# A change to a kernel

A Trainium2 kernel in raw Bass. Each change is traced through the code before it is run; then its result is given, and at the end why.

## The inputs

The reference program's inputs, by name, type and shape:

~~~text
x: float32 [8, 256, 256]
cond_64: float32 [8, 64]
fside_16xSxS_0: float32 [16, 256, 256]
mask_BxS_bk0: bool [8, 256]
L0_cond_wt: float32 [8, 256]
L0_cond_wg: float32 [8, 64]
L0_cond_w_gate: float32 [8, 256, 128]
L0_cond_w_up: float32 [8, 256, 128]
L0_cond_w_down: float32 [8, 128, 256]
L0_cond_sw_gate: float32 [256, 256]
L0_cond_sw_up: float32 [256, 256]
L0_cond_sw_down: float32 [256, 256]
L0_ffn_Wg: float32 [256, 8]
L0_ffn_bg: float32 [8]
L0_ffn_W1: float32 [8, 256, 512]
L0_ffn_b1: float32 [8, 512]
L0_ffn_W2: float32 [8, 512, 256]
L0_ffn_b2: float32 [8, 256]
L1_cond_g_in: float32 [256]
L1_cond_null_attn_bias: float32 [16]
L1_cond_Wq: float32 [256, 1024]
L1_cond_Wkv: float32 [256, 128]
L1_cond_Wo: float32 [1024, 256]
L1_cond_g_out: float32 [256]
L1_ffn_gate_w: float32 [16, 256]
L1_ffn_expert_bias: float32 [16]
L1_ffn_w1: float32 [16, 128, 256]
L1_ffn_b1: float32 [16, 128]
L1_ffn_w2: float32 [16, 256, 128]
L1_ffn_b2: float32 [16, 256]
L1_ffn_w3: float32 [16, 128, 256]
L1_ffn_b3: float32 [16, 128]
L1_ffn_sw1: float32 [256, 256]
L1_ffn_sb1: float32 [256]
L1_ffn_sw2: float32 [256, 256]
L1_ffn_sb2: float32 [256]
L1_ffn_sw3: float32 [256, 256]
L1_ffn_sb3: float32 [256]
~~~

## The kernel

This version passes the check below. Parts that the changes do not touch are left out, as marked.

~~~python
from contextlib import ExitStack
import concourse.bass as bass
from concourse import mybir
F32 = mybir.dt.float32
F16 = mybir.dt.float16
I32 = mybir.dt.int32
U32 = mybir.dt.uint32
U8 = mybir.dt.uint8
ALU = mybir.AluOpType
ACT = mybir.ActivationFunctionType
AX_X = mybir.AxisListType.X
P = 128
BATCH, SEQ, DIM = 8, 256, 256
TOKENS = BATCH * SEQ
# ... lines 15 to 23 left out
QT = SEQ // P
KEYS0, KEYS1 = 1 + P, 1 + SEQ
# ... lines 26 to 29 left out
KEYS = KEYS0 + KEYS1
# ... lines 31 to 47 left out
def wait(eng, sem, value):
    if not isinstance(value, int) or value > 0:
        eng.wait_ge(sem, value)
def steps(eng, n, body, lead, lag, first=RING, by=RING):
# ... lines 52 to 60 left out
def one(ap, i):
    return ap[:, bass.ds(i, 1), :].rearrange("p o n -> p (o n)")
class Ring:
    def __init__(self, sem, name, depth=RING, part_of=None):
# ... lines 65 to 73 left out
        self.before = list(ring.count)
# ... lines 75 to 77 left out
        self.after = list(ring.count)
# ... lines 79 to 118 left out
    def __init__(self, sem, name, kept, per_quad, x_of, hT, parts, w_in, w_out, b_in):
        self.x_of, self.hT, self.parts, self.w_in, self.w_out, self.b_in = x_of, hT, parts, w_in, w_out, b_in
        self.kept, self.per_quad = kept, per_quad
        self.h_mm = sem(f"{name}_h_mm")
        self.part_ready = sem(f"{name}_part_ready")
        self.h_leaky = sem(f"{name}_h_leaky") if b_in is None else None
        self.h_ready = sem(f"{name}_h_ready")
        self.y_mm = sem(f"{name}_y_mm")
        self.y_out = sem(f"{name}_y_out")
    def parts_after(self, i):
        return 2 * min(i + 1, KEPT) + max(0, i + 1 - KEPT)
    def gated_after(self, i):
        return self.parts_after(i) if self.b_in is None else 2 * KEPT + i + 1
class Route:
    def __init__(self, carve, region):
        self.lg, self.key, self.tmp, self.oh1, self.oh2, self.sc, self.pos, self.small = carve(region, [256] * 8)
        self.row_f, self.ends = self.small[:, 160:192], self.small[:, 112:128]
        self.both = region[:, 3 * 256:5 * 256].rearrange("p (c n) -> p c n", c=2)
class Attention:
    def __init__(self, sem, loads):
        self.loads = loads
        self.loaded = sem("c_loaded")
        self.pairs_loaded = sem("c_pairs_loaded")
        self.out_rstd = sem("c_out_rstd")
        self.x_biased = sem("c_x_biased")
        self.var_done = sem("c_var_done")
# ... lines 145 to 150 stand in the diff
        self.xn_ready = sem("c_xn_ready")
        self.xn_turned = sem("c_xn_turned")
        self.xnT_ready = sem("c_xnT_ready")
        self.kv_mm = sem("c_kv_mm")
        self.kT_ready = sem("c_kT_ready")
        self.v_ready = sem("c_v_ready")
        self.qr_mm = sem("c_qr_mm")
        self.qr_ready = sem("c_qr_ready")
        self.s_mm = sem("c_s_mm")
        self.mask_ready = sem("c_mask_ready")
        self.bm_ready = sem("c_bm_ready")
        self.score_ready = sem("c_score_ready")
        self.p_ready = sem("c_p_ready")
        self.rec_done = sem("c_rec_done")
        self.blocks_turned = sem("c_blocks_turned")
        self.blocks_stored = None
        self.blocks_loaded = None
        self.pv_mm = sem("c_pv_mm")
        self.o_ready = sem("c_o_ready")
        self.wo_mm = sem("c_wo_mm")
        self.out_raw = sem("c_out_raw")
        self.out_step = sem("c_out_step")
        self.z_step = sem("c_z_step")
        self.weighted = sem("c_weighted")
def build(nc, io):
    ctx = ExitStack()
    with ctx:
        def sb(name, shape, dt=F32):
            return ctx.enter_context(nc.sbuf_tensor(name, shape, dt))
        def sem(name):
            return ctx.enter_context(nc.semaphore(name))
# ... lines 182 to 187 left out
        x2 = sb("x2", [P, TT, DIM])
        acc = sb("acc", [P, TT, DIM])
# ... lines 190 to 197 left out
        a_xT = x2[:, :, :].rearrange("p t n -> p (t n)")
# ... lines 199 to 212 left out
        d_w13, d_w2, d_s13, d_s2, d_b13, d_b2, d_sb13, c_kT, _, d_wr = carve(
            region_bd, [8192, 4096, 1024, 512, 32, 4096, 4, KEYS1 + 1, 2 * P, DEEP * PAIR * 2 * KD * P])
# ... lines 215 to 253 left out
        (c_xn, c_xnT, c_qr, c_bm, c_sc, c_p, c_nullo, c_oT, c_mp, c_small, c_gat, c_v, c_rec) = carve(
            work, [512, 1024, 512, 4 * KEYS, 2 * KEYS, 4 * KEYS, DIM, 512, KEYS, 24, 1024, 2 * QT * DH, 4])
        c_gat = c_gat.rearrange("p (r c n) -> p r c n", r=QT, c=2)
        c_xn = c_xn.rearrange("p (i n) -> p i n", i=QT)
# ... lines 258 to 288 left out
        iota_p16 = sb("iota_p16", [P, P], F16)
        iota_t = sb("iota_t", [P, 48])
        iota_128 = sb("iota_128", [P, 48])
        token_id1 = sb("token_id1", [P, 2, TT])
        past_row = sb("past_row", [P, 48])
        rank8 = sb("rank8", [P, 16])
        not_first = sb("not_first", [P, 8, TT])
        ones_f = sb("ones_f", [P, P])
        a_wt = sb("a_wt", [P, KD, 8])
        b_wg = sb("b_wg", [P, KD, 8])
        b_bg = sb("b_bg", [P, 8])
        d_gw = sb("d_gw", [P, KD, 16])
        d_eb = sb("d_eb", [P, 16])
        condT = sb("condT", [64, BATCH])
        a_wgT = sb("a_wgT", [64, 8])
        cg = sb("cg", [64, BATCH, 8])
        lg_g = sb("lg_g", [P, BATCH, 8])
        g_in = sb("g_in", [P, KD])
        d_sb2 = sb("d_sb2", [P, DIM])
        g_out = sb("g_out", [P, DIM])
        nvb = sb("nvb", [P, DH])
        nv2 = sb("nv2", [P, 1])
        nk2 = sb("nk2", [P, 1])
        nullb = sb("nullb", [P, HEADS])
        mask8 = sb("mask8", [P, BATCH, SEQ], U8)
# ... lines 314 to 322 stand in the diff
        psHT = ctx.enter_context(nc.psum_tensor("psHT", [P, 2, 512], F32))
        psS = (psH, psHT)
        psY = ctx.enter_context(nc.psum_tensor("psY", [P, 512], F32))
        psL = ctx.enter_context(nc.psum_tensor("psL", [P, 512], F32))
        psM = ctx.enter_context(nc.psum_tensor("psM", [P, 512], F32))
        router_x = [b[:, 0:DIM].rearrange("p (k n) -> p k n", k=KD) for b in (psX, psY)]
        pair_x = [b.rearrange("p (i k n) -> p i k n", i=PAIR, k=KD) for b in (psX[:, :], psL[:, :], psHT[:, 0, :])]
        pair_h = [b.rearrange("p (i j n) -> p i j n", i=PAIR, j=2) for b in (psH[:, 0, :], psH[:, 1, :], psHT[:, 1, :])]
        pair_y = [b.rearrange("p (i n) -> p i n", i=PAIR) for b in (psY[:, :], psM[:, :])]
        ffn_x = [b[:, 0:DIM].rearrange("p (k n) -> p k n", k=KD) for b in (psX, psL)]
        ffn_h = [psH[:, 0, :], psH[:, 1, :], psHT[:, 0, :], psHT[:, 1, :]]
        quad_x = [b[:, 0:DIM].rearrange("p (k n) -> p k n", k=KD) for b in (psX, psY, psHT[:, 0, :], psHT[:, 1, :])]
        shared_y = [b[:, 0:DIM] for b in (psX, psY)]
        last_y = [b[:, 0:DIM] for b in (psX, psY, psL, psM)]
        ffn_y = [b[:, 0:DIM] for b in (psY, psM)]
        rows_x = psX[:, :].rearrange("p (k i n) -> p k i n", k=KD, i=QT)
        keys_x = psX[:, 0:SEQ]
        values_x = psX[:, SEQ:512].rearrange("p (i n) -> p i n", i=QT)
        y0_dram = nc.dram_tensor("y0_scratch", [TOKENS, DIM], F32, kind="Internal").ap()
        d_in = nc.dram_tensor("d_rows", [16 * TOKENS, ZROW], F32, kind="Internal").ap()
        blocks_dram = nc.dram_tensor("c_blocks", [4, 4, P, PIECE], F32, kind="Internal").ap()
        def by_tile(dram):
            return dram.rearrange("(t p) d -> t p d", p=P)
        def dram_tile(dram, t):
            return by_tile(dram)[bass.ds(t, 1), :, :].rearrange("o p d -> (o p) d")
# ... lines 348 to 357 left out
        def wait_slot_free(eng, use, s0, off):
            wait(eng, use.sems[off % RING], done_dmas(use, s0, off) - 16 * use.dmas)
# ... lines 360 to 391 left out
        fA = ffn("af", A.NT, 256, 1, "leaky", st=A,
                 w_in=lambda j, k, t: a_wr[:, t % (DEEP * PAIR), k * 2 * P + j * P:k * 2 * P + (j + 1) * P],
                 w_out=lambda j, e: one(a_down, e), b_in=None, b_out=None)
        fB = ffn("bf", B.NT, 512, 4, "gelu", st=B,
                 w_in=lambda j, k, r: b_w1[:, r, (k * 4 + j) * P:(k * 4 + j + 1) * P],
                 w_out=lambda j, e: b_w2[:, bass.ds(e, 1), j, :].rearrange("p o n -> p (o n)"),
                 b_in=lambda e: one(b_b1, e).unsqueeze(2).to_broadcast([P, 4, P]), b_out=lambda e: one(b_b2, e))
        fD = ffn("df", D.NT, 256, 1, "silu", st=D,
                 w_in=lambda j, k, t: d_wr[:, t % (DEEP * PAIR), k * 2 * P + j * P:k * 2 * P + (j + 1) * P],
                 w_out=lambda j, e: one(d_w2, e), b_in=lambda j, e: d_b13[:, j, bass.ds(e, 1)], b_out=lambda e: one(d_b2, e))
# ... lines 402 to 408 left out
        def d_x_of(k, q):
            both = acc[:, QUAD * q:QUAD * q + QUAD, :].rearrange("p t n -> p (t n)")
# ... lines 411 to 439 left out
        def pe_turn_tokens(pe, st, rows, t, banks, u):
            wait(pe, st.tokT_ready, t - len(banks) + 1)
# ... lines 442 to 452 left out
        def pe_router_quads(pe, st, w):
# ... lines 454 to 467 left out
            for q in range(quads + 1):
                if q < quads:
                    pe.wait_ge(x_chunk.sems[q], 16)
                for t in range(QUAD * q, min(QUAD * q + QUAD, TT)):
                    pe_turn_tokens(pe, st, acc[:, t, :], t, quad_x, t)
# ... lines 473 to 535 left out
        def pe_shared_out(pe, sh, q):
            pe.wait_ge(sh.h_ready, CHUNKS * (q + 1))
            for i in range(QUAD):
                t = QUAD * q + i
                wait(pe, sh.y_out, t - 1)
# ... lines 541 to 578 left out
        def pe_shared_rest_a(pe, sh):
# ... lines 580 to 585 left out
            def out(q):
                wait(pe, B.tokT_ready, turned_before[q])
# ... lines 588 to 604 left out
        def act_shared_keep(act, sh, i):
            c = i % CHUNKS
            act.wait_ge(sh.h_mm, i + 1)
            for n, bank in enumerate((psH, psHT)):
                part = sh.parts[:, i, n, :]
                if sh.b_in is None:
                    nc.scalar.copy(part, bank[:, c, :]).then_inc(sh.part_ready, 1)
                else:
                    nc.scalar.activation(part, bank[:, c, :], ACT.Identity, bias=sh.b_in[:, n * CHUNKS + c:n * CHUNKS + c + 1]
# ... lines 614 to 619 left out
        def act_shared_gate(act, sh, i):
# ... lines 621 to 623 left out
            nc.scalar.activation(sh.parts[:, i - KEPT, 0, :], psH[:, c, :], ACT.Silu, bias=sh.b_in[:, c:c + 1]).then_inc(sh.part_ready, 1)
        def act_shared_y(act, sh, q):
            for t in range(QUAD * q, QUAD * q + QUAD):
                act.wait_ge(sh.y_mm, t + 1)
                nc.scalar.copy(acc[:, t, :], shared_y[t % 2]).then_inc(sh.y_out, 1)
        def act_shared_rest_d(act, sh):
# ... lines 630 to 632 left out
            for own in range(SUMMED):
                for c in range(2):
                    t = TT - SUMMED + own
                    last = nc.scalar.activation(gate_diagonal(own, c), ident[:, :], ACT.Identity, scale=gates[:, c, t:t + 1])
            last.then_inc(sh.part_ready, 1)
        def act_shared_rest_a(act, sh):
            def turned(first, last):
                for t in range(first, last):
                    act.wait_ge(B.tok_turned, t + 1)
                    wait(act, B.logits_done, t - 1)
                    nc.scalar.copy(xrT[:, t % 2, :, :], router_x[t % 2]).then_inc(B.tokT_ready, 1)
# ... lines 644 to 676 left out
        def pe_ffn_pairs(pe, f):
            experts = Experts(pe, f)
            def turn(p):
                wait(pe, f.xT_ready, p - DEEP + 1)
# ... lines 681 to 685 left out
            def products_in(p):
                pe.wait_ge(f.xT_ready, p + 1)
                wait(pe, f.h_ready, p - DEEP + 1)
# ... lines 689 to 695 left out
            def products_out(p):
                pe.wait_ge(f.h_ready, p + 1)
                wait(pe, f.y_out, p - 1)
# ... lines 699 to 718 left out
        def pe_ffn_b(pe, f):
            experts = Experts(pe, f)
            def turn(s0, u):
                t = s0 + u
                pe.wait_ge(*rows_landed(f, s0, u))
                wait(pe, f.xT_ready, t - 1)
# ... lines 725 to 727 left out
            def body(s0, u):
                if live(s0, u + 1, f.n):
                    turn(s0, u + 1)
                if live(s0, u, f.n):
                    t = s0 + u
                    pe.wait_ge(f.xT_ready, t + 1)
                    wait(pe, f.h_pre, t - RING + 1)
# ... lines 735 to 740 left out
                if live(s0, u - 2, f.n):
# ... lines 742 to 744 left out
                    wait(pe, f.y_out, t - 1)
# ... lines 746 to 756 left out
        def act_router_quads(act, st):
            def logits(q):
# ... lines 759 to 761 left out
                nc.scalar.copy(logitsT[0:st.E, q % 2, :], psH[0:st.E, q % 2, :]).then_inc(logitsT_ready, 1)
            for t in range(TT):
                act.wait_ge(st.tok_turned, t + 1)
                nc.scalar.copy(a_xT[:, :, t * P:(t + 1) * P], quad_x[t % QUAD]).then_inc(st.tokT_ready, 1)
                if t >= QUAD and t % QUAD == QUAD - 1:
                    logits(t // QUAD - 1)
        def act_ffn_pairs(act, f):
# ... lines 769 to 772 left out
            def place_w(p):
                wait(act, f.h_mm, p - DEEP + 1)
                for t in f.tiles(p):
                    nc.scalar.copy(f.w_ring[:, t % (DEEP * PAIR), :], f.w_of(experts.of(t))).then_inc(f.w_ready, 1)
            def copy_x(p):
                n = len(f.tiles(p))
                act.wait_ge(f.turned, p + 1)
                wait(act, f.h_mm, p - DEEP + 1)
                nc.scalar.copy(xT[:, p % DEEP, 0:n, :, :], pair_x[p % DEEP][:, 0:n, :, :]).then_inc(f.xT_ready, 1)
            def gate(p):
                n = len(f.tiles(p))
                act.wait_ge(f.h_mm, p + 1)
                wait(act, f.y_mm, p - RING + 1)
                if f.kind == "leaky":
                    nc.scalar.mul(hT[:, p % RING, 0:n, :], pair_h[p % DEEP][:, 0:n, 0, :], 0.01).then_inc(f.h_pre, 1)
                else:
                    for t in f.tiles(p):
                        nc.scalar.activation(hT[:, p % RING, t % PAIR, :], pair_h[p % DEEP][:, t % PAIR, 0, :], ACT.Silu,
                                             bias=f.b_in(0, experts.of(t))).then_inc(f.h_pre, 1)
# ... lines 792 to 823 left out
        def act_ffn_b(act, f):
            experts = Experts(act, f)
            def copy_x(s0, o):
                t, h = s0 + o, o % 2
                act.wait_ge(f.turned, t + 1)
                wait(act, f.h_mm, t - 1)
                nc.scalar.copy(b_xT[:, h, :, :], ffn_x[h]).then_inc(f.xT_ready, 1)
# ... lines 831 to 846 left out
        def dve_ffn_b(dve, f):
            experts = Experts(dve, f)
            def body(s0, u):
                if live(s0, u, f.n):
# ... lines 851 to 853 left out
                    wait(dve, f.y_mm, t - RING + 1)
# ... lines 855 to 962 left out
        def dve_second_choice(dve, st, first):
# ... lines 964 to 970 left out
            v.tensor_tensor(sc, lg, w1[:, part].unsqueeze(2).to_broadcast([P, m, E]), ALU.subtract).then_inc(st.exp_wanted, 1)
        def dve_route(dve, st):
# ... lines 973 to 1010 left out
            done(v.tensor_tensor(base_e, end_e, nt_e, ALU.subtract))
# ... lines 1012 to 1021 left out
            done(v.tensor_tensor(slot_f, slot_f, st.rt.row_f, ALU.subtract))
# ... lines 1023 to 1061 left out
        def act_route(act, st):
            n = TT * st.E
            act.wait_ge(st.exp_wanted, 2)
            nc.scalar.activation(st.rt.sc[:, 0:n], st.rt.sc[:, 0:n], ACT.Exp, scale=0.5 if st is A else 0.2).then_inc(st.exp_done, 1)
        def act_experts(act, st):
            E = st.E
            act.wait_ge(st.known, 1)
            nc.scalar.activation(ramp[:, 0:E - 1], st.rt.ends[:, 0:E - 1], ACT.Relu, scale=-1.0 / P, bias=tile_col[:, 1:2], accum_out=ramp[:, 16:17])
            nc.scalar.activation(ramp[:, 8:8 + E - 1], st.rt.ends[:, 0:E - 1], ACT.Relu, scale=-1.0 / P, bias=tile_col[:, 0:1], accum_out=ramp[:, 17:18]
                                 ).then_inc(st.experts_known, 1)
            act.wait_ge(st.experts_known, 1)
            nc.scalar.activation(ramp[:, 18:19], ramp[:, 17:18], ACT.Identity, scale=-1.0, bias=ramp[:, 16:17]).then_inc(st.experts_known, 1)
        def act_expert_row(act, st):
            act.wait_ge(st.experts_known, 3)
            nc.scalar.copy(tile_expert[0:1, 0:st.NT], psX[0:1, 0:st.NT]).then_inc(st.experts_known, 1)
        def act_rows(act, st):
            act.wait_ge(st.known, 2)
            for q in range(FIRST_ROWS // QUAD):
                quad = eq_row[:, QUAD * q:QUAD * q + QUAD, :]
                for k in range(QUAD * q, QUAD * q + QUAD):
                    last = nc.scalar.activation(eq_row[:, k, :], iota_p16[:, :], ACT.Square, scale=-1.0, bias=st.rt.row_f[:, k:k + 1])
                last.then_inc(st.eqrow_other, 1)
                act.wait_ge(st.eqrow_other, 2 * q + 1)
                nc.scalar.activation(quad, quad, ACT.Relu, scale=-1.0, bias=1.0).then_inc(st.eqrow_other, 1)
# ... lines 1086 to 1113 left out
        def sp_load_rows(sp, st):
# ... lines 1115 to 1118 left out
            for t in range(f.n):
# ... lines 1120 to 1124 left out
                row = sp.snap(at[t % RING], min_val=0, max_val=16 * TOKENS - P)
                sp.dma_start(d_rows[:, t % ROWS, :], d_in[bass.ds(row, P), :]).then_inc(f.loaded.sems[t % ROWS], 16)
# ... lines 1127 to 1175 left out
        C = Attention(sem, 16 * 6)
        first_pair = Use(tokens_stored, 1)
        C.blocks_stored = Use(RingOf((tokens_stored, 0, 2)), NPAIR * BATCH)
        C.blocks_loaded = Use(RingOf((tokens_stored, 2, 4)), NPAIR * BATCH)
# ... lines 1180 to 1185 left out
        def pe_queries(pe, k, j, odd, b):
            if j == 0:
                pe.wait_ge(C.xnT_ready, 2 * b + 2)
            wait(pe, C.qr_ready, k)
# ... lines 1190 to 1193 left out
        def pe_scores(pe, p, j, b):
            pe.wait_ge(C.qr_ready, p + 1)
            if j == 0:
                pe.wait_ge(C.kT_ready, b + 1)
            wait(pe, C.score_ready, 2 * (p - 1))
            for i, (a, z) in enumerate(((0, KEYS0), (KEYS0, KEYS))):
                for o in range(2):
                    half = slice(DH * o, DH * o + DH)
                    last = pe.matmul(psS[j % 2][:, o, a:z], c_qr[half, j % 2, i * P:(i + 1) * P], c_kT[half, i:i + z - a],
                                     start=True, stop=True)
            last.then_inc(C.s_mm, 1)
        def pe_sum(pe, p, j, b):
# ... lines 1206 to 1208 left out
            wait(pe, C.o_ready, p)
# ... lines 1210 to 1215 left out
        def pe_out(pe, p, j, b):
            pe.wait_ge(C.o_ready, p + 1)
            if j == 0:
                wait(pe, C.out_raw, 2 * b)
# ... lines 1220 to 1223 left out
        def pe_rows(pe, b):
            pe.wait_ge(C.xn_ready, 2 * b + 2)
            wait(pe, C.v_ready, b)
            if b >= 3:
                pe.wait_ge(D.psx_read, 2 * (b - 3) + 1)
            for i in range(QT):
                for k in range(KD):
                    last = pe.transpose(rows_x[:, k, i, :], c_xn[:, i, k * P:(k + 1) * P], ident[:, :])
            last.then_inc(C.xn_turned, 1)
        def pe_kv(pe, b, odd):
            pe.wait_ge(C.xnT_ready, 2 * b + 2)
            for k in range(KD):
                pe.matmul(keys_x, c_wkk[:, k, :], c_xnT[:, odd, k, :],
# ... lines 1237 to 1241 left out
            last.then_inc(C.kv_mm, 1)
# ... lines 1243 to 1254 left out
        def pe_z_logits(pe, b, bank):
            pe.wait_ge(D.tokT_ready, b + 1)
            zT = acc[:, QT * b:QT * b + QT, :].rearrange("p i n -> p (i n)").rearrange("p (k i n) -> p k i n", k=KD, i=QT)
# ... lines 1258 to 1324 left out
                if s >= 1:
                    pe_out(pe, s - 1, (s - 1) % NPAIR, (s - 1) // NPAIR)
        def batches(eng, batch):
            for b in range(BATCH):
                batch(eng, b, b % 2, b == 0, b == BATCH - 1)
        def pe_attention(pe):
            pe_null(pe)
            pe_keep_clock(pe, 64)
            pe_rows(pe, 0)
            pe_kv(pe, 0, 0)
            pe_queries(pe, 0, 0, 0, 0)
            pe_queries(pe, 1, 1, 0, 0)
            pe_scores(pe, 0, 0, 0)
            pe_queries(pe, 2, 2, 0, 0)
            batches(pe, pe_batch)
            pairs = NPAIR * BATCH
            for j in range(NPAIR - LAG, NPAIR):
                pe_sum(pe, pairs - NPAIR + j, j, BATCH - 1)
                if j == NPAIR - LAG:
                    pe_z_logits(pe, BATCH - 2, psX)
                pe_out(pe, pairs - NPAIR + j - 1, j - 1, BATCH - 1)
            pe_out(pe, pairs - 1, NPAIR - 1, BATCH - 1)
        def act_rowsT(act, b, odd):
            act.wait_ge(C.xn_turned, b + 1)
            wait(act, C.kv_mm, b - 1)
# ... lines 1350 to 1355 stand in the diff
            for dst, src in ((c_mp[:, 1:KEYS0], m[:, 0:P]), (c_mp[:, KEYS0:KEYS - 1], m)):
                nc.scalar.activation(dst, src, ACT.Copy, scale=-HIDDEN_KEY, bias=HIDDEN_KEY).then_inc(C.mask_ready, 1)
        def act_queries(act, k, j):
            act.wait_ge(C.qr_mm, k + 1)
            wait(act, C.s_mm, k - 1)
            nc.scalar.mul(c_qr[:, j % 2, :], psY[:, 0:SEQ], -(float(DH) ** -0.5)).then_inc(C.qr_ready, 1)
        def act_exp(act, p, j, o):
            act.wait_ge(C.score_ready, 2 * p + ORDER.index(o) + 1)
            wait(act, C.blocks_turned, 3 * (p - 2) + ORDER.index(o) + 1)
            for i, (a, z) in enumerate(((0, KEYS0), (KEYS0, KEYS))):
                nc.scalar.activation(c_p[:, j % 2, o, a:z], c_sc[:, o, a:z], ACT.Exp, scale=-1.0,
                                     bias=c_min[:, o, i:i + 1], accum_out=c_sum[:, j % 2, o, i:i + 1]
                                     ).then_inc(C.p_ready, 1)
        def act_load_d(act, p):
            if p < 8:
                act.dma_start(d_w2[:, 2 * p:2 * p + 2, :], io["d_w2"][:, 2 * p:2 * p + 2, :]).then_inc(D.weights_loaded, 16)
            elif p < 12:
                dst, name = ((d_s13, "d_s13"), (d_s2, "d_s2"), (d_sb13, "d_sb13"), (d_b13, "d_b13"))[p - 8]
                act.dma_start(dst, io[name]).then_inc(D.weights_loaded, 16)
        def act_load_pairs(act, b):
            wait(act, B.combined, 2 * b)
            for i in range(QT):
                act.dma_start(c_gat[:, i, :, :], pair_rows(B, 2 * b + i)).then_inc(C.pairs_loaded, 16)
        def act_zT(act, b):
            act.wait_ge(D.tok_turned, b + 1)
            nc.scalar.copy(acc[:, QT * b:QT * b + QT, :].rearrange("p i n -> p (i n)"), psX[:, :]).then_inc(D.tokT_ready, 1)
        def act_dispatch_end(act):
            sh = D.shared
            act_shared_keep(act, sh, 0)
            act_zT(act, BATCH - 1)
            act_shared_keep(act, sh, 1)
            act_shared_keep(act, sh, 2)
            act.wait_ge(D.exp_wanted, 1)
            nc.scalar.activation(d_sel[:, :, :], d_sel[:, :, :], ACT.Sigmoid).then_inc(D.exp_done, 1)
            nc.scalar.activation(in_mv[:, :, 0], in_mv[:, :, 0], ACT.Silu).then_inc(D.exp_done, 1)
            act_shared_keep(act, sh, 3)
        def act_batch(act, b, odd, first, last):
            for j in range(NPAIR):
                p = 8 * b + j
# ... lines 1395 to 1400 stand in the diff
                    act_queries(act, p + 3, j + 3)
                if more:
                    act_exp(act, p + 1, j + 1, ORDER[1])
                act_load_d(act, p)
# ... lines 1405 to 1418 stand in the diff
            act_queries(act, 2, 2)
# ... lines 1420 to 1425 stand in the diff
                dve.wait_ge(landed, first_pair.after[0] if i == 0 else 16)
                nc.vector.scalar_tensor_tensor(out=row, in0=c_gat[:, i, 0, :], scalar=gates[:, 0, i:i + 1], in1=row,
                                               op0=ALU.mult, op1=ALU.add).then_inc(B.combine_step, 1)
                dve.wait_ge(B.combine_step, i + 1)
                nc.vector.scalar_tensor_tensor(out=row, in0=c_gat[:, i, 1, :], scalar=gates[:, 1, i:i + 1], in1=row,
                                               op0=ALU.mult, op1=ALU.add).then_inc(B.combined, 1)
                dve.wait_ge(B.combined, i + 1)
                nc.vector.bn_stats(in_stats[:, i, :], row).then_inc(C.row_step, 1)
        def dve_row_stats(dve, b):
            for i in range(QT):
                nc.vector.bn_stats(in_stats[:, i, :], one(x2[:, :, :], 2 * b + i)).then_inc(C.row_step, 1)
        def dve_row_moments(dve, b):
            for i in range(QT):
# ... lines 1439 to 1457 stand in the diff
            nc.vector.scalar_tensor_tensor(out=c_v[:, b % 2, :, :], in0=values_x[:, :, 0:DH], scalar=1.0,
                                           in1=nvb[:, :].unsqueeze(1).to_broadcast([P, QT, DH]), op0=ALU.mult, op1=ALU.subtract
                                           ).then_inc(C.v_ready, 1)
        def dve_scores_wait(dve, p):
            dve.wait_ge(C.s_mm, p + 1)
            dve.wait_ge(C.bm_ready, 2 * p + 2)
        def dve_scores(dve, p, j, o):
            if p > 0:
                dve.wait_ge(C.p_ready, 4 * (p - 1) + 2 * ORDER.index(o) + 2)
            for i, (a, z) in enumerate(((0, KEYS0), (KEYS0, KEYS))):
                last = nc.vector.tensor_tensor_reduce(c_sc[:, o, a:z], psS[j % 2][:, o, a:z], c_bm[:, 2 * (j % 2) + o, a:z], 1.0, -LOWEST,
                                                      ALU.add, ALU.min, c_min[:, o, i:i + 1])
            last.then_inc(C.score_ready, 1)
        def dve_sums(dve, p, j):
            dve.wait_ge(C.p_ready, 4 * p + 4)
            wait(dve, C.blocks_turned, 3 * p)
            nc.vector.reciprocal(c_rec, c_sum[:, j % 2, :, :].rearrange("p o i -> p i o")).then_inc(C.rec_done, 1)
        def dve_recs(dve, p):
            dve.wait_ge(C.rec_done, p + 1)
            for i in range(QT):
                last = nc.vector.transpose(out=c_x1[:, p % 2, :, 2 * (QT + 1) + i, :].rearrange("p b (o n) -> p b o n", o=2),
                                           in_=c_rec[:, i, :].unsqueeze(1).unsqueeze(3).to_broadcast([P, 4, 2, 16]))
            last.then_inc(C.blocks_turned, 1)
        def dve_blocks(dve, p, j, o):
            n = ORDER.index(o)
            dve.wait_ge(C.p_ready, 4 * p + 2 * n + 2)
            if p >= 2 and n == 0:
                wait_dma(dve, C.blocks_stored, 0, p - 2)
            nc.vector.transpose(out=c_x1[:, p % 2, :, (QT + 1) * o:(QT + 1) * (o + 1), :].rearrange("p b i q -> p i b q"),
                                in_=c_p[:, j % 2, o, 1:1 + BLOCK].rearrange("p (i b q) -> p i b q", b=4, q=32)).then_inc(C.blocks_turned, 1)
        def dve_o(dve, p, j):
            dve.wait_ge(C.pv_mm, p + 1)
            wait_dma(dve, C.blocks_loaded, 0, p)
            wait(dve, C.wo_mm, p - 1)
            nc.vector.tensor_tensor(c_oT[:, j % 2, :].rearrange("p (i a q) -> p i a q", i=QT, a=4),
                                    psL[:, 0:SEQ].rearrange("p (i a q) -> p i a q", i=QT, a=4),
                                    c_x2[:, p % 2, :, 2 * (QT + 1):, :].rearrange("p a i q -> p i a q"), ALU.mult).then_inc(C.o_ready, 1)
        def dve_out_raw(dve, b):
            dve.wait_ge(C.wo_mm, 8 * b + 8)
            for i in range(QT):
                nc.vector.tensor_tensor(one(acc[:, :, :], 2 * b + i), psM[:, i * DIM:(i + 1) * DIM], c_nullo, ALU.add).then_inc(C.out_raw, 1)
        def dve_out_stats(dve, b):
            for i in range(QT):
                nc.vector.bn_stats(out_stats[:, i, :], one(acc[:, :, :], 2 * b + i)).then_inc(C.out_step, 1)
        def dve_out_moments(dve, b):
            for i in range(QT):
# ... lines 1504 to 1516 stand in the diff
            ins.then_inc(D.route_step, 1)
        def dve_settled(dve):
            wait(dve, D.route_step, settled[0])
        def dve_key(dve, b, bank):
            dve.wait_ge(D.logits_done, b + 1)
            dve_settled(dve)
            logits = bank[:, 0:32].rearrange("p (i e) -> p i e", i=QT)
            settling(nc.vector.tensor_copy(t_raw, logits))
            nc.vector.tensor_tensor(t_key, logits, d_eb[:, :].unsqueeze(1).to_broadcast([P, QT, 16]), ALU.add).then_inc(D.psx_read, 1)
        t_work = t_tmp.rearrange("p (c i e) -> p c i e", c=2, i=QT)
        def per_row(ap):
            return ap.unsqueeze(2).to_broadcast([P, QT, 16])
        def dve_best(dve, b, c):
            top, tmp, rank = t_top[:, 2 * c:2 * c + 2], t_work[:, 0, :, :], rank8[:, 0:16].unsqueeze(1).to_broadcast([P, QT, 16])
            dve.wait_ge(D.psx_read, 2 * b + 1)
            dve_settled(dve)
            settling(nc.vector.tensor_reduce(top, t_key, AX_X, ALU.max))
            dve_settled(dve)
            settling(nc.vector.tensor_tensor(tmp, t_key, per_row(top), ALU.is_equal))
            dve_settled(dve)
            settling(nc.vector.tensor_tensor(tmp, tmp, rank, ALU.mult))
        def dve_onehot(dve, b, c):
            tmp, den = t_work[:, 0, :, :], t_den[:, 0:2]
            dve_settled(dve)
            settling(nc.vector.tensor_reduce(den, tmp, AX_X, ALU.max))
# ... lines 1542 to 1581 left out
        def dve_tables(dve):
# ... lines 1583 to 1600 left out
            settling(v.tensor_tensor(st, end, nt, ALU.subtract))
# ... lines 1602 to 1644 left out
            if j == 1 and b >= 3:
                dve_place(dve, b - 3, psX)
            if j == 2 and b >= 3:
                dve_dest(dve, b - 3)
            if j == 3 and b >= 3:
                dve_counted(dve, b - 3)
            if j == 4 and b >= 2:
                dve_best(dve, b - 2, 0)
            if j == 5 and b >= 2:
                dve_onehot(dve, b - 2, 0)
            if j == (5 if last else 6) and b >= 2:
                dve_best(dve, b - 2, 1)
            if j == (5 if last else 7) and b >= 2:
                dve_onehot(dve, b - 2, 1)
            if j == 6 and last:
                dve_chosen(dve, b - 2)
                dve_place(dve, b - 2, psX)
            if j == 7 and last:
                dve_dest(dve, b - 2)
                dve_counted(dve, b - 2)
        def dve_batch(dve, b, odd, first, last):
            for j in range(NPAIR):
                p = 8 * b + j
                s = p - LAG
                more = not (last and j == NPAIR - 1)
                dve_blocks(dve, p, j, ORDER[0])
# ... lines 1671 to 1676 stand in the diff
                dve_blocks(dve, p, j, ORDER[1])
                dve_sums(dve, p, j)
                dve_recs(dve, p)
                if s >= 0:
# ... lines 1681 to 1709 stand in the diff
            for a in (0, KEYS1):
                nc.vector.tensor_copy(c_kT[:, a:a + 1], nk2[:, :]).then_inc(C.kT_fixed, 1)
            dve.wait_ge(C.kT_fixed, 2)
            dve.wait_ge(x_loaded, 16)
            dve_first_batch(dve)
# ... lines 1715 to 1725 stand in the diff
                dve_scores(dve, 0, 0, o)
            batches(dve, dve_batch)
            for j in range(NPAIR - LAG, NPAIR):
                dve_o(dve, NPAIR * (BATCH - 1) + j, j)
            dve_key(dve, BATCH - 2, psX)
            dve_out_raw(dve, BATCH - 1)
            dve.wait_ge(C.out_raw, 2 * BATCH)
            dve_out_stats(dve, BATCH - 1)
            dve.wait_ge(C.out_step, 4 * BATCH - 2)
# ... lines 1735 to 1741 stand in the diff
            dve_chosen(dve, BATCH - 2)
            dve_place(dve, BATCH - 2, psM)
            dve_dest(dve, BATCH - 2)
            dve_counted(dve, BATCH - 2)
            dve_key(dve, BATCH - 1, psL)
            dve_best(dve, BATCH - 1, 0)
            dve_onehot(dve, BATCH - 1, 0)
            dve_best(dve, BATCH - 1, 1)
            dve_onehot(dve, BATCH - 1, 1)
            dve_chosen(dve, BATCH - 1)
            dve_place(dve, BATCH - 1, psM)
            dve_dest(dve, BATCH - 1)
            dve_tables(dve)
            dve_gates_d(dve)
        def pool_bm(pool, b, p, j, o):
            if j == 0 and o == ORDER[0]:
                pool.wait_ge(C.mask_ready, 2 * b + 2)
            wait(pool, C.score_ready, 2 * p + ORDER.index(o) - 3)
            pool.tensor_tensor(c_bm[:, 2 * (j % 2) + o, :], c_mp, c_bias[:, 2 * j + o, :], ALU.subtract).then_inc(C.bm_ready, 1)
        def pool_pairs_wait(pool, b, h):
            if h == 0:
                pool.wait_ge(C.pairs_loaded, 32 * b + 16)
            else:
                pool.wait_ge(C.weighted, 4 * b - 4 + h)
            if h > 0 and h % 2 == 0:
                pool.wait_ge(B.combine_step, 2 * b + h // 2)
        def pool_pairs(pool, b, h):
            if h > 0:
                i, c = divmod(h - 1, 2)
                row = one(x2[:, :, :], 2 * b + i)
                pool.tensor_tensor(row, row, c_gat[:, i, c, :], ALU.add).then_inc(B.combined if c else B.combine_step, 1)
# ... lines 1773 to 1776 left out
        def pool_row_rstd(pool, b):
            pool.wait_ge(C.var_done, b + 1)
            pool.tensor_tensor(in_rstd[:, :], in_rstd[:, :], minus_half[:, 0:QT], ALU.pow).then_inc(C.rstd_done, 1)
        def pool_add_bias(pool, b):
            for i in range(QT):
                row = one(x2[:, :, :], 2 * b + i)
                pool.tensor_tensor(row, row, d_sb2[:, :], ALU.add).then_inc(C.x_biased, 1)
        def pool_out_rstd(pool, b):
            pool.wait_ge(C.out_var, b + 1)
            pool.tensor_tensor(out_rstd[:, :], out_rstd[:, :], minus_half[:, 0:QT], ALU.pow).then_inc(C.out_rstd, 1)
        def pool_z(pool, b):
# ... lines 1788 to 1792 left out
            for i in range(QT):
                pool.tensor_tensor(d_stage[:, b % 2, 0, i, 0:DIM], acc[:, 2 * b + i, :], g_out[:, :], ALU.mult).then_inc(D.token_ready, 1)
# ... lines 1795 to 1803 left out
            if n == 0:
                pool.wait_ge(D.dest_ready, b + 1)
                pool.wait_ge(D.token_ready, 4 * b + 4)
            if n == 0 and b == 0:
                pool.wait_ge(D.zeroed, 16)
            c, i = divmod(n, QT)
            pool.indirect_dma_start(out=d_in, out_offset=bass.IndirectOffsetOnAxis(ap=t_dest[:, b % 2, n:n + 1], axis=0),
                                    in_=d_stage[:, b % 2, c, i, :], in_offset=None).then_inc(D.dispatched.sems[n], 16)
        def pool_batch(pool, b, odd, first, last):
            for j in range(NPAIR):
                p = 8 * b + j
                over = (j + 2) // NPAIR
                for n, o in enumerate(ORDER):
                    h = 2 * j + n
                    if h <= 2 * QT and not last:
                        pool_pairs_wait(pool, b + 1, h)
                    if j == 4 and n == 0:
                        pool.wait_ge(C.xn_ready, 2 * b + 2)
                    if j == 7 and n == 0 and not first:
                        pool.wait_ge(C.z_step, 2 * b)
                    if not (last and over):
                        pool_bm(pool, b + over, p + 2, (j + 2) % NPAIR, o)
                    if h <= 2 * QT and not last:
                        pool_pairs(pool, b + 1, h)
                    if j == 4 and n == 0:
# ... lines 1829 to 1835 stand in the diff
                    if j == 7 and n == 1 and not first:
                        pool_z_again(pool, b - 1)
                    if j == 7 and last:
                        pool_dispatch(pool, b - 2, 2 * n)
                        pool_dispatch(pool, b - 2, 2 * n + 1)
                if j == 3 and not last:
                    pool_row_rstd(pool, b + 1)
        def pool_biases(pool, t):
            n = t - RING - 20
            if n == 0:
                pool.wait_ge(C.loaded, C.loads)
            if n in (0, 1):
                a = (0, KEYS - 1)[n]
                pool.tensor_copy(c_bias[:, :, a:a + 1].rearrange("p h o -> p (h o)"), nullb[:, :]).then_inc(C.bias_ready, 1)
            elif n in (2, 4):
                a = (1, KEYS0 + P)[(n - 2) // 2]
                own = c_bias[:, :, a:a + P].rearrange("p h (b k) -> p h b k", b=4)
                pool.affine_select(out=own, in_=own, compare_op=ALU.is_ge, fill=-HIDDEN_KEY, base=0,
                                   pattern=[[0, HEADS], [-1, 4], [-4, 32]], channel_multiplier=1).then_inc(C.bias_ready, 1)
            elif n == 6:
                pool.memset(stage_flat, 0.0).then_inc(C.bias_ready, 1)
        def pool_attention(pool):
            for a in (0, KEYS - 1):
                pool.memset(c_mp[:, a:a + 1], 0.0).then_inc(C.bias_ready, 1)
            pool.wait_ge(C.bias_ready, 7)
# ... lines 1861 to 1866 left out
            pool.wait_ge(C.z_step, 2 * BATCH)
# ... lines 1868 to 1875 left out
        def sp_pairs(sp, b):
            wait(sp, B.combined, 2 * b)
# ... lines 1878 to 1890 left out
        def sp_load_blocks(sp, p):
            r = p % 4
            wait_dma(sp, C.blocks_stored, 0, p)
            wait(sp, C.o_ready, p - 1)
# ... lines 1895 to 1917 left out
        first = [(a_wt, "a_wt"), (condT, "condT"), (a_wgT, "a_wgT")]
# ... lines 1919 to 1925 left out
        def _(sp):
            x_tiles = io["x"].rearrange("(t p) d -> p t d", p=P)
            for q in range(TT // QUAD):
                sp.dma_start(acc[:, q * QUAD:(q + 1) * QUAD, :], x_tiles[:, q * QUAD:(q + 1) * QUAD, :]
# ... lines 1930 to 1944 left out
            sp.dma_start(x2[:, :, :], x_tiles).then_inc(x_loaded, 16)
# ... lines 1946 to 1948 left out
            bias = io["fside"].rearrange("h (i p) j -> i p h j", p=P)
            sp.dma_start(c_bias[:, :, 1:KEYS0], bias[0, :, :, 0:P]).then_inc(C.loaded, 16)
            sp.wait_ge(fB.turned, 4 * RING)
            sp.dma_start(c_bias[:, :, KEYS0:KEYS - 1], bias[1]).then_inc(C.loaded, 16)
# ... lines 1953 to 2044 left out
        def _(dve):
# ... lines 2046 to 2058 left out
            def combine_a(first, last):
                for t in range(first, last):
# ... lines 2061 to 2063 left out
                    wait(dve, B.tok_turned, t - RING + 1)
                    wait_slot_free(dve, B.token_stored, t - u, u)
                    weighted(A, 0, u, t, xr[:, u, :], acc[:, t, :]).then_inc(A.combine_step, 1)
# ... lines 2067 to 2091 left out
            def with_shared(first, last):
                for t in range(first, last):
                    dve.wait_ge(sh.y_mm, t + 1)
                    v.tensor_tensor(x2[:, t, :], x2[:, t, :], last_y[t % RING], ALU.add).then_inc(sh.y_out, 1)
            def results_last(first, last):
                for t in range(first, last):
# ... lines 2098 to 2101 left out
                    weighted(D, 0, u, t, x2[:, t, :], x2[:, t, :]).then_inc(step, 1)
                    dve.wait_ge(step, t + 1)
                    weighted(D, 1, u, t, xr[:, u, :], x2[:, t, :]).then_inc(D.combined, 1)
            def shared_last(first, last):
                for t in range(first, last):
# ... lines 2107 to 2109 left out
                    v.tensor_tensor(xr[:, u, :], x2[:, t, :], last_y[u], ALU.add).then_inc(D.combined, 1)
# ... lines 2111 to 2173 left out
def kernel(**inputs):
# ... lines 2175 to 2179 left out
    for name, a in layout(inputs).items():
        arrays[f"in_{name}"] = a
        io[name] = nc.dram_tensor(f"in_{name}", a.shape, mybir.dt.from_np(a.dtype), kind="ExternalInput").ap()
    io["out"] = nc.dram_tensor("out", (TOKENS, DIM), F32, kind="ExternalOutput").ap()
# ... lines 2184 to 2186 left out
~~~

## The check

Each version is built for the chip and then run in the instruction-level simulator with its race detector on. The run must end, and the outputs must be finite and agree with the reference within bounds. A version can fail by a data race, a semaphore race, a deadlock, NaN or inf, wrong values, a read of memory that it has not written, or a refusal by the build. The simulator fills memory that was never written with NaN and refuses most reads of bytes that still belong to an earlier tile.

## Change 1, to the kernel above

~~~diff
--- before.py
+++ after.py
@@ -145,6 +145,8 @@
         self.out_var = sem("c_out_var")
         self.row_step = sem("c_row_step")
         self.rstd_done = sem("c_rstd_done")
+        self.in_shifted = sem("c_in_shifted")
+        self.out_shifted = sem("c_out_shifted")
         self.bias_ready = sem("c_bias_ready")
         self.kT_fixed = sem("c_kT_fixed")
         self.null_mm = sem("c_null_mm")
@@ -314,9 +316,11 @@
         in_stats = sb("in_stats", [P, QT, 6])
         in_mv = sb("in_mv", [P, QT, 2])
         in_rstd = sb("in_rstd", [P, QT])
+        in_shift = sb("in_shift", [P, QT])
         out_stats = sb("out_stats", [P, QT, 6])
         out_mv = sb("out_mv", [P, QT, 2])
         out_rstd = sb("out_rstd", [P, QT])
+        out_shift = sb("out_shift", [P, QT])
         minus_half = sb("minus_half", [P, QT])
         psX = ctx.enter_context(nc.psum_tensor("psX", [P, 512], F32))
         psH = ctx.enter_context(nc.psum_tensor("psH", [P, 2, 512], F32))
@@ -1350,6 +1354,22 @@
             for k in range(KD):
                 nc.scalar.activation(c_xnT[:, odd, k, :], rows_x[:, k, :, :].rearrange("p i n -> p (i n)"), ACT.Identity,
                                      scale=g_in[:, k:k + 1]).then_inc(C.xnT_ready, 1)
+        def act_normal_rows(act, b):
+            act.wait_ge(C.in_shifted, b + 1)
+            wait(act, C.xn_turned, b)
+            for i in range(QT):
+                nc.scalar.activation(c_xn[:, i, :], one(x2[:, :, :], 2 * b + i), ACT.Identity, scale=in_rstd[:, i:i + 1],
+                                     bias=in_shift[:, i:i + 1]).then_inc(C.xn_ready, 1)
+        def act_out(act, b):
+            act.wait_ge(C.out_shifted, b + 1)
+            for i in range(QT):
+                row = one(acc[:, :, :], 2 * b + i)
+                nc.scalar.activation(row, row, ACT.Identity, scale=out_rstd[:, i:i + 1], bias=out_shift[:, i:i + 1]).then_inc(C.z_step, 1)
+        def act_k(act, b):
+            act.wait_ge(C.kv_mm, b + 1)
+            wait(act, C.s_mm, 8 * b)
+            nc.scalar.copy(c_kT[:, 1:KEYS1].rearrange("p (i b k) -> p i b k", i=QT, b=4),
+                           keys_x.rearrange("p (i k b) -> p i b k", i=QT, b=4)).then_inc(C.kT_ready, 1)
         def act_mask(act, b):
             wait(act, C.bm_ready, 16 * b)
             m = mask8[:, bass.ds(b, 1), :].rearrange("p o n -> p (o n)")
@@ -1395,6 +1415,8 @@
                 more = not (last and j == NPAIR - 1)
                 if more:
                     act_exp(act, p + 1, j + 1, ORDER[0])
+                if j == 3 and not last:
+                    act_normal_rows(act, b + 1)
                 if j == 4 and not last:
                     act_rowsT(act, b + 1, 1 - odd)
                 if not (last and j + 3 >= NPAIR):
@@ -1405,14 +1427,19 @@
                 if j == 4 and b + 2 < BATCH:
                     act_load_pairs(act, b + 2)
                 if j == 5 and not last:
+                    act_k(act, b + 1)
                     act_mask(act, b + 1)
+                if j == 6 and not first:
+                    act_out(act, b - 1)
                 if j == 2 and b >= 2:
                     act_zT(act, b - 2)
                 if j == 7 and last:
                     act_zT(act, b - 1)
         def act_attention(act):
             nc.scalar.activation(a_wgT[:, :], a_wgT[:, :], ACT.Exp)
+            act_normal_rows(act, 0)
             act_rowsT(act, 0, 0)
+            act_k(act, 0)
             act_mask(act, 0)
             act_queries(act, 0, 0)
             act_queries(act, 1, 1)
@@ -1420,6 +1447,7 @@
             for o in ORDER:
                 act_exp(act, 0, 0, o)
             batches(act, act_batch)
+            act_out(act, BATCH - 1)
         def dve_first_batch(dve):
             for i, landed in enumerate((first_pair.sems[0], C.pairs_loaded)):
                 row = x2[:, i, :]
@@ -1439,19 +1467,13 @@
                 nc.vector.bn_aggr(in_mv[:, i, :], in_stats[:, i, :]).then_inc(C.row_step, 1)
         def dve_row_variances(dve, b):
             dve.wait_ge(C.row_step, 4 * b + 4)
+            wait(dve, C.xn_ready, 2 * b)
             nc.vector.tensor_scalar(in_rstd[:, :], in_mv[:, :, 1:2].rearrange("p i o -> p (i o)"), LN_EPS, None, ALU.add
                                     ).then_inc(C.var_done, 1)
-        def dve_rows(dve, b):
+        def dve_row_shift(dve, b):
             dve.wait_ge(C.rstd_done, b + 1)
-            wait(dve, C.xn_turned, b)
-            for i in range(QT):
-                nc.vector.tensor_scalar(c_xn[:, i, :], one(x2[:, :, :], 2 * b + i), in_mv[:, i, 0:1], in_rstd[:, i:i + 1],
-                                        ALU.subtract, ALU.mult).then_inc(C.xn_ready, 1)
-        def dve_k(dve, b):
-            dve.wait_ge(C.kv_mm, b + 1)
-            wait(dve, C.s_mm, 8 * b)
-            nc.vector.tensor_copy(c_kT[:, 1:KEYS1].rearrange("p (i b k) -> p i b k", i=QT, b=4),
-                                  keys_x.rearrange("p (i k b) -> p i b k", i=QT, b=4)).then_inc(C.kT_ready, 1)
+            nc.vector.scalar_tensor_tensor(out=in_shift[:, :], in0=in_mv[:, :, 0:1].rearrange("p i o -> p (i o)"), scalar=-1.0,
+                                           in1=in_rstd[:, :], op0=ALU.mult, op1=ALU.mult).then_inc(C.in_shifted, 1)
         def dve_v(dve, b):
             dve.wait_ge(C.kv_mm, b + 1)
             wait(dve, C.pv_mm, 8 * (b - 1))
@@ -1504,13 +1526,13 @@
                 nc.vector.bn_aggr(out_mv[:, i, :], out_stats[:, i, :]).then_inc(C.out_step, 1)
         def dve_out_variances(dve, b):
             dve.wait_ge(C.out_step, 4 * b + 4)
+            wait(dve, C.z_step, 2 * b)
             nc.vector.tensor_scalar(out_rstd[:, :], out_mv[:, :, 1:2].rearrange("p i o -> p (i o)"), LN_EPS, None, ALU.add
                                     ).then_inc(C.out_var, 1)
-        def dve_out(dve, b):
+        def dve_out_shift(dve, b):
             dve.wait_ge(C.out_rstd, b + 1)
-            for i in range(QT):
-                row = one(acc[:, :, :], 2 * b + i)
-                nc.vector.tensor_scalar(row, row, out_mv[:, i, 0:1], out_rstd[:, i:i + 1], ALU.subtract, ALU.mult).then_inc(C.z_step, 1)
+            nc.vector.scalar_tensor_tensor(out=out_shift[:, :], in0=out_mv[:, :, 0:1].rearrange("p i o -> p (i o)"), scalar=-1.0,
+                                           in1=out_rstd[:, :], op0=ALU.mult, op1=ALU.mult).then_inc(C.out_shifted, 1)
         settled = [0]
         def settling(ins):
             settled[0] += 1
@@ -1671,6 +1693,10 @@
                 dve_dispatch_start(dve, b, j, last)
                 if j == 0 and not first:
                     dve_v(dve, b)
+                if j == 3 and not last:
+                    dve.wait_ge(C.row_step, 4 * b + 6)
+                    dve_row_moments(dve, b + 1)
+                    dve_row_variances(dve, b + 1)
                 if more:
                     dve_scores_wait(dve, p + 1)
                     dve_scores(dve, p + 1, j + 1, ORDER[0])
@@ -1681,29 +1707,22 @@
                     dve_o(dve, s, s % NPAIR)
                 if j == 4 and not first:
                     dve_out_raw(dve, b - 1)
-                if j == 6 and not last:
-                    dve_k(dve, b + 1)
                 if j == 2 and not last:
                     dve.wait_ge(B.combined, 2 * b + 4)
                     dve_row_stats(dve, b + 1)
-                if j == 3 and not last:
-                    dve.wait_ge(C.row_step, 4 * b + 6)
-                    dve_row_moments(dve, b + 1)
                 if j == 5 and not first:
                     dve.wait_ge(C.out_step, 4 * b - 2)
                     dve_out_moments(dve, b - 1)
+                    dve_out_variances(dve, b - 1)
                 if more:
                     dve_scores(dve, p + 1, j + 1, ORDER[1])
                 if j == 4 and not first:
                     dve.wait_ge(C.out_raw, 2 * b)
                     dve_out_stats(dve, b - 1)
                 if j == 3 and not last:
-                    dve_row_variances(dve, b + 1)
-                    dve_rows(dve, b + 1)
+                    dve_row_shift(dve, b + 1)
                 if j == 5 and not first:
-                    dve_out_variances(dve, b - 1)
-                if j == 6 and not first:
-                    dve_out(dve, b - 1)
+                    dve_out_shift(dve, b - 1)
                 dve_dispatch(dve, b, j, last)
         def dve_attention(dve):
             dve.wait_ge(fB.y_out, B.NT)
@@ -1715,11 +1734,10 @@
             dve.wait_ge(C.row_step, 2)
             dve_row_moments(dve, 0)
             dve_row_variances(dve, 0)
-            dve_rows(dve, 0)
+            dve_row_shift(dve, 0)
             dve.wait_ge(C.null_mm, 1)
             nc.vector.tensor_copy(c_nullo, psM[:, 0:DIM]).then_inc(C.null_mm, 1)
             dve.wait_ge(C.null_mm, 2)
-            dve_k(dve, 0)
             dve_v(dve, 0)
             dve_scores_wait(dve, 0)
             for o in ORDER:
@@ -1735,7 +1753,7 @@
             dve_out_moments(dve, BATCH - 1)
             dve_out_variances(dve, BATCH - 1)
             dve_best(dve, BATCH - 2, 0)
-            dve_out(dve, BATCH - 1)
+            dve_out_shift(dve, BATCH - 1)
             dve_onehot(dve, BATCH - 2, 0)
             dve_best(dve, BATCH - 2, 1)
             dve_onehot(dve, BATCH - 2, 1)
@@ -1829,7 +1847,7 @@
                         pool_add_bias(pool, b)
                     if j in (4, 5) and b >= 3:
                         pool_dispatch(pool, b - 3, 2 * (j - 4) + n)
-                    if j == 6 and n == 0 and not first:
+                    if j == 5 and n == 1 and not first:
                         pool_out_rstd(pool, b - 1)
                     if j == 7 and n == 0 and not first:
                         pool_z(pool, b - 1)
~~~

### Trace

1. Hunks in order.
   - New semaphores `in_shifted`, `out_shifted`.
   - New SBUF tensors `in_shift`, `out_shift`, [P, QT] F32 (8 bytes per partition each).
   - New `act_normal_rows` (x2 to c_xn), `act_out` (acc in place), `act_k` (psX columns 0:256 to c_kT).
   - `act_batch`: normal rows at j=3, k at j=5, out at j=6. `act_attention`: normal rows and k for batch 0, out for batch 7.
   - DVE: `dve_rows`, `dve_k`, `dve_out` go; `dve_row_shift`, `dve_out_shift` come; both variances gain a wait.
   - `dve_batch`: moments and variances move ahead of the scores at j=3; out variances move ahead of the second scores at j=5, and the out shift goes to j=5.
   - DVE prologue and tail follow. Pool's `pool_out_rstd` moves from j=6, n=0 to j=5, n=1.

2. Operands. ACTIVATE computes func(scale·x + bias) with [P,1] pointers (the Trainium skill, ScalarE page). Shift is -mean·rstd, so the result is x·rstd - mean·rstd, the old value. `scalar_tensor_tensor` has an immediate, two SBUF inputs of 128 partitions, both from partition 0. `act_k` has three free dimensions and a PSUM source, which ACT may read. The two new tensors hold 16 bytes per partition. The semaphore total cannot be formed from the printed lines.

3. Input chain, batch 0. `dve_row_moments(0)` brings row_step to 4; variances wait 4, then raise var_done to 1; pool pow raises rstd_done to 1; `dve_row_shift(0)` waits 1 and raises in_shifted to 1; ACT waits 1. Does ACT see pool's in_rstd and DVE's x2 rows? DVE waited rstd_done and the row_step counts that follow the combines before raising in_shifted, so both are behind ACT's single wait.

4. Input chain, middle trip b=3, j=3 (p=27). DVE: wait row_step 18 (16 plus two stats), moments bring 20, variances wait 20 and xn_ready 8. Batches 0..3 gave 8, the last in ACT batch 2. Pool reaches `pool_row_rstd` after bm for pair 29, whose waits are score_ready 51 and 52; DVE issued scores through pair 27 (56) earlier. DVE then runs scores(28, second), which needs p_ready 4·27+4=112, given by ACT at j=2. ACT does exp(28, first), which needs scores(28, first), issued before the shift. Does the shift need anything ACT issues after `act_normal_rows`? Its DVE predecessors need exp of pair 27, queries of pair 28 and bm of pair 28, all earlier. No cycle.

5. Overwrites. in_shift(b) is written after DVE passed xn_ready 2b, which covers both ACT reads of batch b-1. in_rstd is protected by the same wait. c_xn has `wait(act, C.xn_turned, b)`. `pool_add_bias` changes x2 after xn_ready 2b+2, now raised by the ACT reader itself. These close.

6. `act_k(b+1)` at ACT j=5 waits kv_mm b+2 and s_mm 8b+8. Can PE reach pe_scores(8b+7) while ACT stands there? It waits qr_ready 8b+8 (query 8b+7, ACT j=4) and score_ready 2(8b+6) (scores through 8b+5, DVE j=4). Query 8b+8 was also issued by ACT at j=5 before `act_k`. Exp of 8b+6 is complete, so DVE can run all of j=6 too. The PE batch body is left out, so its exact position of pe_kv is not visible; its printed wait, xnT_ready 2(b+1)+2, is met at ACT j=4. `act_mask(b+1)` follows and waits bm_ready 16(b+1), which pool finishes at j=5; pool needs the new mask only at j=6. No cycle from the printed lines.

7. Column 0 and column KEYS1 of c_kT are written by DVE under kT_fixed. PE's wait for DVE's kT_ready once covered them too. Now DVE waits kT_fixed 2, later raises in_shifted, ACT waits it and later raises kT_ready, and PE waits kT_ready. Closed transitively.

8. Who overwrites keys_x after `act_k`? `pe_rows(b)` waits v_ready b, not kT_ready. v_ready used to imply dve_k by queue order. Now PE has already passed pe_scores(8(b-1)), which waits kT_ready b. For b=1 that is pe_scores(0), issued before `batches`. Closed by `pe.wait_ge(C.kT_ready, b + 1)`.

9. Does `dve_v` read the psX bank while `act_k` does? For b≥1: act_k raises kT_ready, pe_scores(8b) raises s_mm to 8b+1, DVE waits that at j=7 of the batch before, and `dve_v(b)` follows at j=0. Ordered. For b=0: `act_k(0)` waits kv_mm 1; `dve_v(0)` waits kv_mm 1 and null_mm; nothing orders them, so both may read one bank in the same quadrants. The Trainium skill's PSUM page says two engines' reads of one bank × quadrant collide on the chip. The bytes are disjoint (columns 0:256 and 256:512) and both are reads. Whether the race detector counts a read against a read is not shown; the data is unharmed in a simulator that only orders writes against accesses. This stays open.

10. Output chain, b=3. DVE j=5: out_step 10, moments to 12, `dve_out_variances(2)` waits 12 and z_step 4, given by act_out(1) in ACT batch 2 at j=6. Pool at j=5, n=1 waits out_var 3, issued before DVE's second scores; pool's bm for pair 30 is already out. DVE's scores(30, second) need only bm of pair 30 (pool j=4), so pool's wait makes no cycle. Shift raises out_shifted to 3; ACT at j=6 waits 3; z_step 6; pool at j=7 waits 6. acc rows were written by DVE and read by bn_stats before out_step, all behind out_shifted.

11. Tail. `dve_out_variances(7)` waits z_step 14, met by act_out(6) in ACT batch 7, j=6. `pe_z_logits(6)` needs tokT_ready 7 from act_zT(6) at j=7, ahead of act_out(7). `dve_best(6, 0)` before `dve_out_shift(7)` needs psx_read, raised by dve_key(6) earlier on the DVE. act_out(7) waits out_shifted 8, which waits out_rstd 8; pool's lines for that are left out and unchanged. No cycle is visible.

12. Prologue. ACT formerly stood in act_rowsT(0) until xn_turned from PE, which follows xn_ready from DVE; now it makes c_xn itself after in_shifted. act_mask(0) was already behind that chain, so pool's first bm waits for nothing new except act_k(0), which needs kv_mm 1 from PE after xnT_ready 2. Closed.

13. Weighing: all data hazards and slot reuse close by named waits. The riskiest new access is ACT's read of psX for the keys; its overwrite is closed by PE's kT_ready wait. The one open item is the first-batch read against read in psX, which would be a bank conflict if the detector counts reads. A pass is the likelier forecast, with a data race as the alternative.

Verdict before the run: it passes the check (chance of passing: 66 in 100).

### Result

The version failed with a data race.

~~~text
PsumBankConflict: PSUM bank conflict (core 0): Activation READ(psX) and the earlier DVE READ(psX) both use PSUM bank 0, partitions 0-31, and nothing orders them: the earlier instruction is DVE instruction #351 and engine Activation is only synchronized with DVE instructions through #349.
Prior Instruction I-11523 : DVE TensorScalarPtr wait:S[c_kv_mm]>=1 out=[dt.float32@work_set+8110:[[8752, 128], [1, 128]]] in=[dt.float32@psX_set+256:[[512, 128], [128, 2], [1, 64]], 1, dt.float32@nvb_set:[[64, 128], [0, 2], [1, 64]]] op0=AluOpType.mult reverse0=False op1=AluOpType.subtract reverse1=False apply_transpose=False is_tensor_scalar_addr=False is_scalar_tensor_tensor=True is_tensor_tensor_scan=False negate_second_output=False  update:S[c_v_ready]++1
Current Instruction I-2044 : ACT TensorCopy wait:S[c_kv_mm]>=1 out=[dt.float32@region_bd_set+17957:[[22535, 128], [1, 256]]] in=[dt.float32@psX_set:[[512, 128], [128, 2], [1, 4], [4, 32]]]  update:S[c_kT_ready]++1
~~~

## Trying a fix

Step 9 left this open. DVE #351 is `dve_v(dve, 0)`, Activation I-2044 is `act_k(act, 0)`; both wait only `c_kv_mm` 1 and read `psX`, bank 0. A repair must order them; DVE waiting `kT_ready` 1 does, as `pe_scores` already does for later batches.

~~~diff
--- before.py
+++ after.py
@@ -1739,4 +1739,5 @@
             nc.vector.tensor_copy(c_nullo, psM[:, 0:DIM]).then_inc(C.null_mm, 1)
             dve.wait_ge(C.null_mm, 2)
+            dve.wait_ge(C.kT_ready, 1)
             dve_v(dve, 0)
             dve_scores_wait(dve, 0)
~~~

`act_k(act, 0)` raises `kT_ready` to 1 on completion, so DVE's read now follows it. Its needs, `in_shifted` 1 and `kv_mm` 1, are raised without `dve_v`, so no cycle forms. The second increment comes from `act_k(act, 1)`, behind the counted one on the same engine. Later batches are ordered through `s_mm`. What remains is a fault that this early stop hid, in the left-out PE or pool lines or the output chain; a pass is likelier. Chance of passing: 82 in 100.

The patched version passed the check.

The run confirms that ordering this pair is enough for the check; the patched version was not run on a chip. The patch cures the fault: `dve_v(dve, 0)` now starts after `act_k(act, 0)` completes. It gives up only the overlap of those two reads, and the change stays whole. Making `act_k` wait for `C.v_ready` 1 in the prologue would order the same pair the other way round.

## Why change 1 failed

The rule comes from the Trainium skill's PSUM page: two engines may not access one PSUM bank in the same quadrant at once, reads against reads and disjoint bytes included. Earlier, `dve_k` and `dve_v` both ran on DVE, so one queue kept them apart.

A chip would be harmed where the reads overlap: that page measured ScalarE and VectorE reads of one bank and quadrant raising `PSUM_COLLISION`, status 1004, mostly with wrong data.

The trace in hindsight. Step 9 found the exact pair, then left it "open" with "the data is unharmed in a simulator that only orders writes against accesses". That behaviour was assumed. No printed line says so, and the PSUM page that the step cites includes reads against reads and disjoint columns, with mostly wrong data for the colliding readers. The finding was strong enough to forecast a data race; step 13 instead weighed it as a mere alternative.

Step 4 also miscounts. For pair 29, `wait(pool, C.score_ready, 2 * p + ORDER.index(o) - 3)` gives 55 and 56, not 51 and 52. Scores through pair 27 supply 56, so its conclusion stands.

Step 9's argument for later batches holds, and the patched version, which adds a wait for batch 0 alone, passed.

To carry over. When one of two accesses to the same PSUM bank and quadrant moves to another engine, check that a semaphore orders the two in every batch, the prologue included; disjoint columns and read-only access do not excuse the overlap.
